# A change to a kernel

A Trainium2 kernel in raw Bass. Each change is traced through the code before it is run; then its result is given, and at the end why.

## The inputs

From the reference program:

~~~python
kernel_name = 'mk_conv_attn_hybrid_d2_conv_nhwc128_81caf2'
~~~

The reference program's inputs, by name, type and shape:

~~~text
x: float32 [2, 64, 64, 128]
L0_conv_W_in: float32 [512, 128]
L0_conv_conv_w: float32 [256, 1, 3, 3]
L0_conv_conv_b: float32 [256]
L0_conv_x_proj_w: float32 [4, 40, 256]
L0_conv_dt_proj_w: float32 [4, 256, 8]
L0_conv_dt_proj_b: float32 [4, 256]
L0_conv_A_logs: float32 [1024, 16]
L0_conv_Ds: float32 [1024]
L0_conv_ln_w: float32 [256]
L0_conv_ln_b: float32 [256]
L0_conv_W_out: float32 [128, 256]
L1_attn_W: float32 [384, 128]
L1_attn_b: float32 [384]
L1_ffn_sigma: float32 [16]
L1_ffn_phi: float32 [4096, 16]
L1_ffn_M_u: float32 [4, 3, 128, 128]
L1_ffn_M_phi_plus: float32 [4, 16, 128, 128]
L1_ffn_M_phi_minus: float32 [4, 16, 128, 128]
L1_ffn_log_weights: float32 [4]
L1_ffn_gumbel: float32 [4]
~~~

## The kernel

This version passes the check below. Parts that the changes do not touch are left out, as marked.

~~~python
from contextlib import ExitStack
import concourse.bass as bass
import numpy as np
from concourse import mybir
fp32 = mybir.dt.float32
fp32r = mybir.dt.float32r
ALU = mybir.AluOpType
ACT = mybir.ActivationFunctionType
ds = bass.ds
P = 128
NB, H, W, C = 2, 64, 64, 128
T = H * W
DI = 256
DT2 = DI // P
NK, NS, NR = 4, 16, 8
WIN = 16
L = 512
# ... lines 18 to 23 stand in the diff
    if order == 0:
        v = view[:, ds(group * 1024, 1024)].rearrange("p (w i j) -> p i w j", w=4, i=WIN)
        return v[:, half * 8:half * 8 + 8]
    v = view.rearrange("p (w x) -> p w x", w=4)[:, :, ds(group * 256, 256)]
    v = v.rearrange("p w (j i) -> p i w j", j=WIN)
    return v[:, half * 8:half * 8 + 8]
def start_counts(nc, semaphores):
    with nc.Block() as block:
        @block.sync
        def _(sp):
            for x in semaphores:
                for one in x if isinstance(x, list) else [x]:
                    sp.sem_inc(one, START)
def constants(nc, m, io):
    with ExitStack() as ctx:
        sb = lambda n, s, d=fp32: ctx.enter_context(nc.sbuf_tensor(n, s, d))
# ... lines 40 to 49 left out
        ps = [ctx.enter_context(nc.psum_tensor(f"wps{i}", [P, 512], fp32)) for i in range(8)]
# ... lines 51 to 149 left out
        def _(pe):
# ... lines 151 to 171 left out
            last.then_inc(multiplied, 1)
            for i in range(NK * DT2):
                last = pe.transpose(ps[2 + i // 4][0:NR, (i % 4) * P:(i % 4) * P + P], dtp[:, i, :], m.ident[:, :])
            last.then_inc(multiplied, 1)
# ... lines 176 to 182 stand in the diff
        w_conv = sb("w_conv_in", [P, 2, DT2, 9, P], fp32r)
# ... lines 184 to 192 stand in the diff
        block = ctx.enter_context(nc.Block())
        NG = H // WIN
        def rows(r):
            return x_ch[:, 2 * L * r:2 * L * r + 2 * L].rearrange("p (i j) -> p i j", j=W)
# ... lines 197 to 199 left out
        def _(sp):
            x_b = io["x"][ds(b, 1), :, :].rearrange("b (t p) c -> p (b t) c", p=P)
            for i in range(4):
                sp.dma_start(x_tok[:, 8 * i:8 * i + 8, :], x_b[:, 8 * i:8 * i + 8, :]).then_inc(s["x_in"][i], 16)
# ... lines 204 to 222 stand in the diff
        def _(pe):
            for c in range(NCH):
                if c % 2 == 0:
                    pe.wait_ge(s["x_in"][c // 2], START + b * 16 + 16)
                if c >= 2:
                    pe.wait_ge(s["x_ch"], START + b * NCH + (c - 1))
                for i in range(4):
                    last = pe.transpose(pt[c % 2][:, i * P:i * P + P], x_tok[:, 4 * c + i, :], m.ident[:, :])
                last.then_inc(s["x_t"], 1)
            pe.wait_ge(s["w_in"], START + b * 16 + 16)
            pe.wait_ge(s["gn"], START + b * 5 + 1)
# ... lines 234 to 240 stand in the diff
                        pe.wait_ge(s["gated"], START + b * 17 + g * 4 + (2 * half + t))
                        for tap in range(9):
                            di, dj = divmod(tap, 3)
# ... lines 244 to 257 stand in the diff
                act.wait_ge(s["x_t"], START + b * NCH + (c + 1))
                act.copy(x_ch[:, c * L:c * L + L], pt[c % 2][:, :]).then_inc(s["x_ch"], 1)
            act.wait_ge(s["gn"], START + b * 5 + 4)
            act.activation(dev[:, 3:4], dev[:, 2:3], ACT.Sqrt, bias=m.eps[:, 0:1]).then_inc(s["gn_sqrt"], 1)
            act.sem_inc(s["gated"], 1)
# ... lines 263 to 269 stand in the diff
                        src = pc[t][:, :].rearrange("p (i w j) -> p i w j", i=8, w=4)
                        act.activation(scan_order(m.s1[:, t, :], 0, g, half), src, ACT.Silu,
                                       bias=m.conv_b[:, t:t + 1])
                        act.activation(scan_order(m.s2[:, t, :], 1, g, half), src, ACT.Silu,
# ... lines 274 to 280 stand in the diff
            dve.memset(low[:, :, :].bitcast(fp32), 0.0).then_inc(s["padded"], 1)
            for c in range(NCH):
                dve.wait_ge(s["x_ch"], START + b * NCH + (c + 1))
                dve.bn_stats(stats[:, c, :], x_ch[:, c * L:c * L + L]).then_inc(s["stats"], 1)
            dve.wait_ge(s["stats"], START + b * NCH + NCH)
# ... lines 286 to 299 left out
            def centre(r):
                dve.tensor_scalar(rows(r), rows(r), dev[:, 5:6], dev[:, 4:5], ALU.subtract,
                                  ALU.mult).then_inc(s["centred"], 1)
            def keep_low(r):
                dve.wait_ge(s["high"], START + b * NG + (r + 1))
                dve.tensor_tensor(inner(low, r), rows(r), inner(high, r).bitcast(fp32),
                                  ALU.subtract).then_inc(s["normed"], 2 if r == NG - 1 else 1)
            centre(0)
            for r in range(NG):
# ... lines 309 to 314 stand in the diff
    "read_out", "summed", "y_kept", "y_turned", "y_added", "y_begun",
]
def scan_semaphores(nc, ctx):
    return {n: ctx.enter_context(nc.semaphore("s_" + n)) for n in SCAN_SEMAPHORES}
class Chunk:
    def __init__(self, b, k, i, place, parity, first=False, last=False):
        self.k, self.parity, self.first, self.last = k, parity, first, last
        self.g = b * (NK * NCH) + (i + k * NCH)
        self.q = b * (NK * NCH * NS) + (i * NS + k * NCH * NS)
        self.start = place == 0
        self.backward = k >= 2
        self.at = (i * -L + (NCH - 1) * L) if self.backward else i * L
def chunk_stream(eng, b, body):
    for k in range(NK):
        after = Chunk(b, k + 1, 0, 0, 0) if k + 1 < NK else None
        head = Chunk(b, k, 0, 0, 0, first=k == 0)
        tail = Chunk(b, k, NCH - 1, NCH - 1, 1, last=k == NK - 1)
        body(head, Chunk(b, k, 1, 1, 1))
        with eng.Fori(0, (NCH - 2) // 2) as j:
            odd, even = (Chunk(b, k, j * 2 + 1, 1, 1), Chunk(b, k, j * 2 + 2, 2, 0))
# ... lines 335 to 351 stand in the diff
        state = sb("state", [P, 4, DT2, L])
# ... lines 353 to 382 stand in the diff
                at = 2 * d * NB4 * P * P
                src = m.diag_dram[c.parity, at:at + 2 * NB4 * P * P].rearrange("(n p q) -> p n q", n=2 * NB4, p=P)
                sp.dma_start(diag[:, d % 2, :, :, :].rearrange("p n i q -> p (n i) q"), src).then_inc(
                    s[f"diag_in{d % 2}"], 16)
            def widen_c(c, group):
                if not (c.first and group < 2):
                    sp.wait_ge(s["read_out"], START + c.q + (4 * group - 4))
                rows = m.c_dram[c.parity, 4 * group:4 * group + 4, :].rearrange("n l -> (n l)").partition_broadcast(P)
                sp.dma_start(c_wide[:, group % 2, :, :].rearrange("p n l -> p (n l)"), rows).then_inc(
# ... lines 392 to 398 stand in the diff
                    load_diag(c, 1)
# ... lines 400 to 406 stand in the diff
                if nxt:
                    sp.wait_ge(s["c_stored"], START + nxt.g * 32 + 32)
                    load_diag(nxt, 0)
                    widen_c(nxt, 0)
                    load_diag(nxt, 1)
                    widen_c(nxt, 1)
# ... lines 413 to 449 stand in the diff
                elif n % 4 == 1:
                    pe.wait_ge(s[f"diag_in{n // 4 % 2}"], START + c.g * 32 + (16 * (n // 8) + 16))
                for t in range(DT2):
                    if not (c.first and n < 2):
# ... lines 454 to 461 left out
                    last.then_inc(s["driven"], 1)
            def sum_y(c, n):
                if n == 0:
                    pe.wait_ge(s["y_kept"], START + c.g)
                pe.wait_ge(s["read_out"], START + c.q + (n + 1))
# ... lines 467 to 471 left out
                last.then_inc(s["summed"], 1)
            def turn_y(c, t):
                if t == 0:
                    pe.wait_ge(s["y_kept"], START + c.g + 1)
                    pe.wait_ge(s["step_max"], START + c.g * 2 + (2 if c.last else 6 if c.following else 4))
                    pe.wait_ge(s["b_kept"], START + c.g + (1 if c.last else 2))
                else:
                    pe.wait_ge(s["y_added"], START + c.g * 2 + 1)
                for i in range(NB4):
                    last = pe.transpose(p_b[:, i * P:i * P + P], y_tok[:, i, t * P:t * P + P], m.ident[:, :])
# ... lines 482 to 493 stand in the diff
                    if not c.first and n in (6, 7):
# ... lines 495 to 508 stand in the diff
                    if n >= 3:
                        sum_y(c, n - 3)
                    elif not c.first:
                        sum_y(Before(c), NS + n - 3)
                if c.last:
                    sum_y(c, NS - 3)
                    sum_y(c, NS - 2)
                    sum_y(c, NS - 1)
                    turn_y(c, 0)
                    turn_y(c, 1)
# ... lines 519 to 550 stand in the diff
                    act.wait_ge(s["x_kept"], START + c.g * 2 + 2)
                if not (c.first and n < 2):
                    act.wait_ge(s["driven"], START + c.q * 2 + (2 * n - 2))
                for i in range(NB4):
                    last = act.activation(scaled[:, i, :], xu_tok[:, c.parity, i, :], ACT.Copy,
                                          scale=b_tok[:, c.parity, i, n:n + 1])
                last.then_inc(s["scaled"], 1)
            def decays(c, n, t):
                if n == 0:
                    act.wait_ge(s["step"], START + c.g + 1)
                if not (c.first and n < 2):
# ... lines 562 to 589 stand in the diff
                        decays(c, n, 1)
                    times_b(c, 2)
                for n in range(NS):
                    of, at = following(c, nxt, n + 2)
                    if of:
                        decays(of, at, 0)
                        decays(of, at, 1)
                    of, at = following(c, nxt, n + 3)
                    if of and at % 2 == 0:
                        times_b(of, at)
# ... lines 600 to 619 stand in the diff
                    pool.wait_ge(s[f"c_in{n // 4 % 2}"], START + c.g * 32 + (16 * (n // 8) + 16))
                if not (c.first and n < 4):
                    pool.wait_ge(s["summed"], START + c.q + (n - 3))
                wide = c_wide[:, n // 4 % 2, n % 4, :].unsqueeze(1).broadcast_to([P, DT2, L])
                pool.tensor_tensor(read[:, n % 4, :, :], state[:, n % 4, :, :], wide,
                                   ALU.mult).then_inc(s["read_out"], 1)
                end = 0 if c.backward else L - 1
# ... lines 627 to 649 stand in the diff
                if t == 0:
                    if not (c.first and n < 4):
                        dve.wait_ge(s["read_out"], START + c.q + (n - 3))
                        dve.wait_ge(s["carried"], START + c.g * ODD + (n // 2 - 1))
                dve.tensor_tensor_scan(flip(state[:, n % 4, t, :], c), flip(decay[:, n % 2, t, :], c),
                                       flip(p_drive[:, n % 2, t, :], c), 0.0 if c.start else carry[:, n, t:t + 1],
                                       ALU.mult, ALU.add).then_inc(s["scanned"], 1)
# ... lines 657 to 663 stand in the diff
                    column = (c.at // W)
                    y = m.y[:, t, :].rearrange("p (h w) -> p w h", w=W)[:, ds(column, L // H), :]
# ... lines 666 to 681 stand in the diff
                    add_y(c, 1)
            chunk_stream(dve, b, body)
class Before:
    def __init__(self, c):
        self.g, self.q, self.first = c.g + -1, c.q + -NS, False
        self.last, self.following = False, not c.last
        self.last = False
        self.k = c.k - 1 if c.start else c.k
        self.backward = self.k >= 2
        if c.start:
            self.at = 0 if self.backward else (NCH - 1) * L
        else:
            self.at = c.at + (L if self.backward else -L)
# ... lines 695 to 698 left out
def out_semaphores(nc, ctx):
    return {n: ctx.enter_context(nc.semaphore("o_" + n)) for n in OUT_SEMAPHORES}
def norm_and_project(nc, m, io, b):
    s = m.sem_c
    RING = 4
    with ExitStack() as ctx:
        sb = lambda n, sh, d=fp32: ctx.enter_context(nc.sbuf_tensor(n, sh, d))
        ps = lambda n, sh: ctx.enter_context(nc.psum_tensor(n, sh, fp32))
        gate = sb("gate_in", [P, 2, DT2, 2 * L])
# ... lines 708 to 720 left out
        def half(tile, c):
# ... lines 722 to 736 left out
        def _(pe):
# ... lines 738 to 752 left out
            def project(c):
                pe.wait_ge(s["gated"], START + n0 + (c + 1))
                if c >= 2:
                    pe.wait_ge(s["added"], START + n0 + (c - 1))
                for i in range(4):
                    for t in range(DT2):
                        last = pe.matmul(p_out[c % 2][:, i, :], work[:, c % RING, t, i * P:i * P + P], m.w_o[:, t, :],
                                         start=t == 0, stop=t == DT2 - 1)
                last.then_inc(s["product"], 1)
# ... lines 762 to 769 left out
        def _(act):
# ... lines 771 to 782 left out
            def affine(c):
                act.wait_ge(s["scaled"], START + n0 + (c + 1))
                for t in range(DT2):
                    last = act.activation(work[:, c % RING, t, :], centred[:, c % RING, t, :], ACT.Identity,
                                          bias=m.ln_b[:, t:t + 1], scale=m.ln_w[:, t:t + 1])
# ... lines 788 to 805 left out
        def _(dve):
# ... lines 807 to 813 left out
            def scale(c):
# ... lines 815 to 834 left out
NEAR = 256
VECTORS = 8
BASE, DIFF, NBLK = 16, 28, 42
GROUPS = [
# ... lines 839 to 846 left out
CHUNKS = (2, 3, 1, 0)
# ... lines 848 to 867 left out
def columns(name, vector, lag):
    at = BEGIN.get(name, 0)
# ... lines 870 to 876 left out
def attention_and_taps(nc, m, io, t_out_dram):
    NBLK = T // L
    with ExitStack() as ctx:
        sb = lambda n, sh, d=fp32: ctx.enter_context(nc.sbuf_tensor(n, sh, d))
        ps = lambda n, sh: ctx.enter_context(nc.psum_tensor(n, sh, fp32))
# ... lines 882 to 972 left out
        def _(pe):
# ... lines 974 to 980 left out
            def project(j, w):
                for b in range(NB):
                    if w == 0:
                        pe.wait_ge(s["n_ch"], 2 * j + b + 1)
                        after(pe, "k", 2 * j)
                    else:
                        pe.wait_ge(s["qk_max"], 4 * j + b + 1)
                    pe.matmul(pq[b][:, :], m.w_attn[:, w, :], n_ch[:, b, :], start=True, stop=True).then_inc(s["qk_mm"], 1)
# ... lines 989 to 1000 left out
            def chunk(j, i):
# ... lines 1002 to 1118 left out
                    pool.tensor_tensor(two[:, m2, :], late_by(2 * m2), late_by(2 * m2 + 1), ALU.add).then_inc(f["summed"], 1)
                pool.tensor_copy(vec[:, 0, :], late_by(0)).then_inc(f["summed"], 1)
                pool.tensor_tensor(vec[:, 1, :], late_by(0), late_by(2), ALU.add).then_inc(f["summed"], 1)
                pool.tensor_tensor(vec[:, 2, :], late_by(0), late_by(4), ALU.add).then_inc(f["summed"], 1)
                pool.tensor_tensor(far[:, 0, :], late_by(4), late_by(6), ALU.add).then_inc(f["summed"], 1)
            def last_sums():
                pool.wait_ge(f["summed"], 8)
                pool.tensor_copy(vec[:, 4, :], two[:, 0, :]).then_inc(f["summed"], 1)
                pool.tensor_tensor(vec[:, 5, :], two[:, 0, :], two[:, 1, :], ALU.add).then_inc(f["summed"], 1)
                pool.tensor_tensor(vec[:, 6, :], two[:, 0, :], two[:, 2, :], ALU.add).then_inc(f["summed"], 1)
                pool.tensor_tensor(far[:, 1, :], two[:, 2, :], two[:, 3, :], ALU.add).then_inc(f["summed"], 1)
                pool.wait_ge(f["summed"], 12)
                pool.tensor_tensor(vec[:, 3, :], vec[:, 1, :], far[:, 0, :], ALU.add).then_inc(f["summed"], 1)
                pool.tensor_tensor(vec[:, 7, :], vec[:, 5, :], far[:, 1, :], ALU.add).then_inc(f["summed"], 1)
# ... lines 1133 to 1300 left out
        sb = lambda n, s, d=fp32: ctx.enter_context(nc.sbuf_tensor(n, s, d))
# ... lines 1302 to 1309 left out
        past = m.acc
        pt = [ctx.enter_context(nc.psum_tensor(f"upt{i}", [P, 512], fp32)) for i in range(4)]
# ... lines 1312 to 1400 left out
def spectral(nc, m, io, out):
    with ExitStack() as keep:
# ... lines 1403 to 1405 left out
        m.taps_dram = nc.dram_tensor("taps_scratch", [VECTORS, 2, KF * 2, HALF + PAD], fp32, kind="Internal").ap()
# ... lines 1407 to 1422 left out
def filter_and_mix(nc, m, io):
    with ExitStack() as ctx:
        sb = lambda n, sh, d=fp32: ctx.enter_context(nc.sbuf_tensor(n, sh, d))
# ... lines 1426 to 1430 left out
        shared = blocks[:, 48:56, :].rearrange("p (r k) c -> p r k c", k=2)
# ... lines 1432 to 1452 left out
        def _(sp):
            def load(name, k):
                at, home = BEGIN.get(name, 0), HOME[name]
                view = window[home][:, :, 0:2 * WIDTH[home]].rearrange("p z (k w) -> p z k w", k=2)
                for v, low, top in RUNS[name]:
                    width = top - low + P + 1
                    for z in range(2):
                        rows = m.taps_dram[v, z][ds(k * 2, 2), :]
# ... lines 1461 to 1496 left out
        def _(pe):
# ... lines 1498 to 1505 left out
            def slot(n, i):
                g, source = divmod(i, 2)
                full, diagonal = GROUPS[g]
# ... lines 1509 to 1514 left out
                for j, (v, lag, blk) in enumerate(full):
                    if i in (16, 18) and v == 1:
                        half = "w" if i == 16 else "v"
# ... lines 1518 to 1574 left out
        def _(dve):
# ... lines 1576 to 1587 left out
            def scale_weights(n, k, kind):
                for r in range(1, FRACS):
                    dve.wait_ge(s["built"], START + n * 8 + (4 * kind + 1 + r))
                    weight = m.frac_filter[:, r, ds(k, 1)]
                    ins = dve.scalar_tensor_tensor(mix_now[:, kind, r, :], m_sum[:, r, :], weight,
# ... lines 1593 to 1616 left out
            def join(n, i):
# ... lines 1618 to 1621 left out
                to = filtered[:, (g - 6) // 2 % 2, source, :, g % 2 * NEAR:g % 2 * NEAR + NEAR]
# ... lines 1623 to 1638 left out
            def add(n, j):
                chunk = CHUNKS[j]
# ... lines 1641 to 1677 left out
def add_and_store(nc, m, out):
    with ExitStack() as ctx:
        sem = lambda n: ctx.enter_context(nc.semaphore("g_" + n))
        tokens = ctx.enter_context(nc.sbuf_tensor("tokens", [P, NB, T // 256, 2, C], fp32))
        bank = [ctx.enter_context(nc.psum_tensor(f"p_out{i}", [P, L], fp32)) for i in range(8)]
# ... lines 1683 to 1688 left out
        def rows(dram, b):
# ... lines 1690 to 1715 left out
        def _(dve):
            for n, (b, chunk, par) in enumerate(order):
# ... lines 1718 to 1721 left out
                dve.tensor_tensor(t, t, bank[n % 8][:, :].rearrange("p (t c) -> p t c", c=C), ALU.add).then_inc(added, 1)
def shifted_rows(rows, first, width):
    return bass.AP(tensor=rows.tensor, offset=rows.offset + first, ap=[[1, P], [HALF + PAD, 2], [1, width]])
# ... lines 1725 to 1734 left out
def program(nc, io, out):
# ... lines 1736 to 1738 left out
    with ExitStack() as ctx:
        sb = lambda n, s, d=fp32: ctx.enter_context(nc.sbuf_tensor(n, s, d))
        sem = lambda n: ctx.enter_context(nc.semaphore(n))
        m.gate_dram = nc.dram_tensor("gate_scratch", [NB, P, DT2, T], fp32, kind="Internal").ap()
        m.t_dram = nc.dram_tensor("token_scratch", [NB, T, C], fp32, kind="Internal").ap()
        m.t2_dram = nc.dram_tensor("attended_scratch", [NB, T, C], fp32, kind="Internal").ap()
        m.diag_dram = nc.dram_tensor("diag_scratch", [2, ODD * NB4 * P * P], fp32, kind="Internal").ap()
        m.c_dram = nc.dram_tensor("c_scratch", [2, NS, L], fp32, kind="Internal").ap()
        m.ident = sb("ident", [P, P])
# ... lines 1748 to 1751 left out
        with ExitStack() as layer0:
            sb0 = lambda n, s, d=fp32: layer0.enter_context(nc.sbuf_tensor(n, s, d))
# ... lines 1754 to 1765 left out
            m.ln_b = sb0("ln_b", [P, DT2])
            m.w_stored = layer0.enter_context(nc.semaphore("w_stored"))
            constants(nc, m, io)
# ... lines 1769 to 1774 stand in the diff
            m.sem_a["x_in"] = [layer0.enter_context(nc.semaphore(f"a_x_in{i}")) for i in range(4)]
            m.sem_a["gate_out"] = [layer0.enter_context(nc.semaphore(f"a_gate_out{i}")) for i in range(2)]
            m.sem_b = scan_semaphores(nc, layer0)
            m.sem_c = out_semaphores(nc, layer0)
            start_counts(nc, [*m.sem_a.values(), *m.sem_b.values(), *m.sem_c.values()])
# ... lines 1780 to 1797 left out
~~~

## The check

Each version is built for the chip and then run in the instruction-level simulator with its race detector on. The run must end, and the outputs must be finite and agree with the reference within bounds. A version can fail by a data race, a semaphore race, a deadlock, NaN or inf, wrong values, a read of memory that it has not written, or a refusal by the build. The simulator fills memory that was never written with NaN and refuses most reads of bytes that still belong to an earlier tile.

## Change 1, to the kernel above

~~~diff
--- before.py
+++ after.py
@@ -18,6 +18,7 @@
 NCH = T // L
 NB4 = L // P
 ODD = NS // 2
+XD = L
 START = 16
 B_ROW, C_ROW = 32, 64
 def scan_order(view, order, group, half):
@@ -176,7 +177,8 @@
 def convolution(nc, m, io, b):
     with ExitStack() as ctx:
         sb = lambda n, s, d=fp32: ctx.enter_context(nc.sbuf_tensor(n, s, d))
-        x_tok = sb("x_tok", [P, T // P, C])
+        x_tok = m.x_tok
+        prep, chunk = Preparation(m), Chunk(b, 0, 0, 0, 0, first=True)
         x_ch = sb("x_ch", [P, T])
         high = sb("padded_high", [P, H + 2, W + 2], fp32r)
         low = sb("padded_low", [P, H + 2, W + 2], fp32r)
@@ -184,9 +186,9 @@
         stats = sb("gn_stats", [P, NCH, 6])
         mv = sb("gn_mv", [P, 2])
         dev = sb("gn_dev", [P, 6])
-        gate = sb("gate_out", [P, 2, DT2, L])
+        gate = m.gate
         s = m.sem_a
-        pt = [ctx.enter_context(nc.psum_tensor(f"pt{i}", [P, L], fp32)) for i in range(2)]
+        pt = [m.p_prep, m.p_b]
         pg = ctx.enter_context(nc.psum_tensor("pg", [P, L], fp32))
         pc = [ctx.enter_context(nc.psum_tensor(f"pc{i}", [P, L], fp32)) for i in range(2)]
         pz = [ctx.enter_context(nc.psum_tensor(f"pz{i}", [P, L], fp32)) for i in range(2)]
@@ -204,19 +206,24 @@
             sp.wait_ge(m.w_stored, 48)
             sp.dma_start(w_conv[:, :, :, :, :].bitcast(fp32).rearrange("p w t a c -> p (w t a c)"),
                          m.w_conv_dram).then_inc(s["w_in"], 16)
-            with sp.Fori(0, NG) as g:
+            for g in range(NG):
                 for half in range(2):
                     sp.wait_ge(s["gated"], START + b * 17 + g * 4 + (2 * half + 3))
-                    sp.dma_start(m.gate_dram[ds(b, 1), :, :, ds(g * 1024 + half * L, L)].rearrange("b p t l -> (b p) t l"),
-                                 gate[:, half, :, :]).then_inc(s["gate_out"][half], 16)
+                    sp.dma_start(m.gate_dram[ds(b, 1), :, :, g * 1024 + half * L:g * 1024 + half * L + L].rearrange("b p t l -> (b p) t l"),
+                                 gate[half]).then_inc(s["gate_out"][half], 16)
+                if g == 1:
+                    prep.store_rows(sp, nc, chunk)
         @block.gpsimd
         def _(pool):
-            with pool.Fori(0, NG) as g:
+            for g in range(NG):
                 for t in range(DT2):
                     pool.wait_ge(s["gated"], START + b * 17 + g * 4 + (4 + t))
-                    piece = ds(g * 1024, 1024)
+                    piece = slice(g * 1024, g * 1024 + 1024)
                     pool.tensor_tensor(m.y[:, t, piece], m.s1[:, t, piece],
-                                       m.d_skip[:, 8 + t:9 + t].broadcast_to([P, 1024]), ALU.mult)
+                                       m.d_skip[:, 8 + t:9 + t].broadcast_to([P, 1024]),
+                                       ALU.mult).then_inc(m.sem_b["y_begun"], 1)
+                if g == 1:
+                    prep.step_times_u(pool, chunk)
             for half in range(2):
                 pool.wait_ge(s["gate_out"][half], START + b * 64 + 64)
         @block.tensor
@@ -234,7 +241,7 @@
             pe.matmul(pg[:, 0:1], m.group[:, :], mv[:, 0:1], start=True, stop=True).then_inc(s["gn_mm"], 1)
             pe.wait_ge(s["gn"], START + b * 5 + 3)
             pe.matmul(pg[:, 0:1], m.group[:, :], dev[:, 1:2], start=True, stop=True).then_inc(s["gn_mm"], 1)
-            with pe.Fori(0, NG) as g:
+            for g in range(NG):
                 pe.wait_ge(s["normed"], START + b * (NG + 1) + (g + 2))
                 for half in range(2):
                     for t in range(DT2):
@@ -244,14 +251,25 @@
                             for w, x in ((0, high), (0, low), (1, high)):
                                 last = pe.matmul(pc[t][:, :].rearrange("p (i j) -> p i j", j=W),
                                                  w_conv[:, w, t, tap, :],
-                                                 x[:, ds(g * WIN + (8 * half + di), 8), dj:dj + W],
+                                                 x[:, g * WIN + 8 * half + di:g * WIN + 8 * half + di + 8, dj:dj + W],
                                                  start=tap == 0 and w == 0 and x is high, stop=tap == 8 and w == 1)
                         last.then_inc(s["conv_mm"], 1)
                         for w, x in ((0, high), (0, low), (1, high)):
                             last = pe.matmul(pz[t][:, :].rearrange("p (i j) -> p i j", j=W), m.w_z[:, w, t, :],
-                                             x[:, ds(g * WIN + (8 * half + 1), 8), 1:1 + W],
+                                             x[:, g * WIN + 8 * half + 1:g * WIN + 8 * half + 9, 1:1 + W],
                                              start=w == 0 and x is high, stop=w == 1)
                         last.then_inc(s["gate_mm"], 1)
+                        unit = 4 * g + 2 * half + t
+                        if unit == 5:
+                            pe.wait_ge(s["gated"], START + b * 17 + 5)
+                            prep.project(pe, chunk)
+                        if unit == 6:
+                            prep.step_product(pe, chunk, 0)
+                            prep.step_product(pe, chunk, 1)
+                        if unit == 7:
+                            prep.turn_b(pe, chunk)
+                        if unit in (11, 12):
+                            prep.turn_x(pe, chunk, unit - 11)
         @block.scalar
         def _(act):
             for c in range(NCH):
@@ -263,7 +281,7 @@
             for r in range(NG):
                 act.wait_ge(s["centred"], START + b * NG + (r + 1))
                 act.copy(inner(high, r), rows(r)).then_inc(s["high"], 1)
-            with act.Fori(0, NG) as g:
+            for g in range(NG):
                 for half in range(2):
                     for t in range(DT2):
                         act.wait_ge(s["conv_mm"], START + b * 16 + g * 4 + (2 * half + t + 1))
@@ -274,7 +292,19 @@
                                        bias=m.conv_b[:, t:t + 1])
                         act.wait_ge(s["gate_mm"], START + b * 16 + g * 4 + (2 * half + t + 1))
                         act.wait_ge(s["gate_out"][half], START + b * 64 + g * 16)
-                        act.activation(gate[:, half, t, :], pz[t][:, :], ACT.Silu).then_inc(s["gated"], 1)
+                        act.activation(gate[half][:, t, :], pz[t][:, :], ACT.Silu).then_inc(s["gated"], 1)
+                        unit = 4 * g + 2 * half + t
+                        if unit == 5:
+                            prep.keep_projection(act, chunk)
+                        if unit == 6:
+                            prep.step_parts(act, chunk)
+                        if unit == 7:
+                            prep.keep_b(act, chunk)
+                            act.preload_act_table_set("natural_log_exp_and_others")
+                            prep.step_exp(act, chunk)
+                            prep.step_ln(act, chunk)
+                        if unit in (11, 12):
+                            prep.keep_x(act, chunk, unit - 11)
         @block.vector
         def _(dve):
             dve.memset(high[:, :, :].bitcast(fp32), 0.0).then_inc(s["padded"], 1)
@@ -309,6 +339,17 @@
                 if r + 1 < NG:
                     centre(r + 1)
                 keep_low(r)
+            def add_second(g, t):
+                dve.wait_ge(s["gated"], START + b * 17 + g * 4 + (4 + t))
+                dve.wait_ge(m.sem_b["y_begun"], START + b * 8 + (2 * g + t + 1))
+                y = m.y[:, t, 1024 * g:1024 * g + 1024].rearrange("p (h w) -> p w h", w=W)
+                x = m.s2[:, t, :].rearrange("p (w h) -> p w h", h=H)[:, :, WIN * g:WIN * g + WIN]
+                dve.scalar_tensor_tensor(y, x, m.d_skip[:, 10 + t:11 + t], y, ALU.mult, ALU.add)
+            for g in range(NG):
+                for t in range(DT2):
+                    add_second(g, t)
+                if g == 1:
+                    prep.finish_step(dve, chunk)
 SCAN_SEMAPHORES = [
     "projected", "xd_kept", "c_stored", "c_in0", "c_in1", "diag_in0", "diag_in1", "b_turned", "b_kept", "step_mm", "step_max",
     "step_abs", "step_exp", "step_ln", "step", "step_u", "x_turned", "x_kept", "scaled", "driven", "decay", "scanned", "carried",
@@ -335,17 +376,114 @@
             body(odd, even)
             body(even, Chunk(b, k, j * 2 + 3, 3, 1))
         body(tail, after)
+def flip(ap, c):
+    return ap[:, ::-1] if c.backward else ap
+def u_of(m, c):
+    return (m.s1 if c.k % 2 == 0 else m.s2)[:, :, ds(c.at, L)]
+class Preparation:
+    def __init__(self, m):
+        self.m, self.s = m, m.sem_b
+    def store_rows(self, sp, nc, c):
+        m, s = self.m, self.s
+        sp.wait_ge(s["xd_kept"], START + c.g + 1)
+        sp.dma_start(m.c_dram[c.parity], m.xd[C_ROW:C_ROW + NS, :]).then_inc(s["c_stored"], 16)
+        image = m.diag_dram[c.parity]
+        diagonals = bass.AP(tensor=image.tensor, offset=image.offset,
+                            ap=[[NB4 * P * P, ODD], [P * P, NB4], [P + 1, P]])
+        rows = m.xd[B_ROW + 1:B_ROW + NS:2, :].rearrange("n (i p) -> n i p", p=P)
+        with nc.allow_non_contiguous_dma(reason="one value to each place of a diagonal"):
+            sp.dma_start(diagonals, rows).then_inc(s["c_stored"], 16)
+    def project(self, pe, c):
+        m, s = self.m, self.s
+        pe.wait_ge(s["x_kept"], START + c.g * 2)
+        for t in range(DT2):
+            last = pe.matmul(m.p_prep[:, :], m.xproj[:, DT2 * c.k + t, :], u_of(m, c)[:, t, :],
+                             start=t == 0, stop=t == DT2 - 1)
+        last.then_inc(s["projected"], 1)
+    def step_product(self, pe, c, t):
+        m, s = self.m, self.s
+        if t == 0:
+            pe.wait_ge(s["xd_kept"], START + c.g + 1)
+        else:
+            pe.wait_ge(s["b_kept"], START + c.g)
+        pe.matmul((m.p_prep, m.p_b)[t][:, :], m.w_dt[0:NR, DT2 * c.k + t, :], m.xd[0:NR, :], start=True,
+                  stop=True).then_inc(s["step_mm"], 1)
+    def turn_b(self, pe, c):
+        m, s = self.m, self.s
+        pe.wait_ge(s["xd_kept"], START + c.g + 1)
+        pe.wait_ge(s["step_max"], START + c.g * 2 + 2)
+        pe.wait_ge(s["y_added"], START + (c.g * 2 + -2))
+        for i in range(NB4):
+            last = pe.transpose(m.p_b[:, i * P:i * P + P], m.xd[:, i * P:i * P + P], m.ident[:, :])
+        last.then_inc(s["b_turned"], 1)
+    def turn_x(self, pe, c, half):
+        m, s = self.m, self.s
+        if half == 0:
+            pe.wait_ge(s["step_u"], START + c.g + 1)
+        else:
+            pe.wait_ge(s["x_kept"], START + c.g * 2 + 1)
+        for i in range(2):
+            for t in range(DT2):
+                at = (2 * half + i) * P
+                last = pe.transpose(m.p_prep[:, i * DI + t * P:i * DI + t * P + P], m.softplus[:, t, at:at + P],
+                                    m.ident[:, :])
+        last.then_inc(s["x_turned"], 1)
+    def keep_projection(self, act, c):
+        m, s = self.m, self.s
+        act.wait_ge(s["projected"], START + c.g + 1)
+        act.wait_ge(s["step_mm"], START + c.g * 2)
+        act.wait_ge(s["b_turned"], START + c.g)
+        act.wait_ge(s["c_stored"], START + c.g * 32)
+        act.copy(m.xd[:, :], m.p_prep[:, :]).then_inc(s["xd_kept"], 1)
+    def keep_b(self, act, c):
+        m, s = self.m, self.s
+        act.wait_ge(s["b_turned"], START + c.g + 1)
+        rows = m.p_b[:, :].rearrange("p (i r) -> p i r", r=P)[:, :, B_ROW:B_ROW + NS]
+        act.copy(m.b_tok[:, c.parity, :, :], rows).then_inc(s["b_kept"], 1)
+    def step_parts(self, act, c):
+        m, s = self.m, self.s
+        if not c.first:
+            act.wait_ge(s["decay"], START + c.q * 2 + -2 * NS)
+        act.wait_ge(s["x_turned"], START + c.g * 2)
+        for t in range(DT2):
+            act.wait_ge(s["step_mm"], START + c.g * 2 + (t + 1))
+            bias = m.dt_b[:, DT2 * c.k + t:DT2 * c.k + t + 1]
+            bank = (m.p_prep, m.p_b)[t]
+            act.activation(m.softplus[:, t, :], bank[:, :], ACT.Abs, bias=bias).then_inc(s["step_abs"], 1)
+            act.activation(m.step[:, c.parity, t, :], bank[:, :], ACT.Relu, bias=bias).then_inc(s["step_max"], 1)
+    def step_exp(self, act, c):
+        m, s = self.m, self.s
+        act.wait_ge(s["step_abs"], START + c.g * 2 + 2)
+        act.activation(m.softplus[:, :, :], m.softplus[:, :, :], ACT.Exp, scale=-1.0).then_inc(s["step_exp"], 1)
+    def step_ln(self, act, c):
+        m, s = self.m, self.s
+        act.wait_ge(s["step_exp"], START + c.g + 1)
+        act.activation(m.softplus[:, :, :], m.softplus[:, :, :], ACT.Ln, bias=1.0).then_inc(s["step_ln"], 1)
+    def keep_x(self, act, c, half):
+        m, s = self.m, self.s
+        act.wait_ge(s["x_turned"], START + c.g * 2 + (half + 1))
+        if not c.first:
+            act.wait_ge(s["scaled"], START + c.g * ODD + -ODD)
+            act.wait_ge(s["driven"], START + c.q * 2 + -2 * NS)
+        act.copy(m.xu_tok[:, c.parity, 2 * half:2 * half + 2, :],
+                 m.p_prep[:, :].rearrange("p (i d) -> p i d", d=DI)).then_inc(s["x_kept"], 1)
+    def finish_step(self, dve, c):
+        m, s = self.m, self.s
+        dve.wait_ge(s["step_ln"], START + c.g + 1)
+        dve.tensor_tensor(m.step[:, c.parity, :, :], m.step[:, c.parity, :, :], m.softplus,
+                          ALU.add).then_inc(s["step"], 1)
+    def step_times_u(self, pool, c):
+        m, s = self.m, self.s
+        pool.wait_ge(s["step"], START + c.g + 1)
+        pool.tensor_tensor(m.softplus, m.step[:, c.parity, :, :], u_of(m, c), ALU.mult).then_inc(s["step_u"], 1)
 def scans(nc, m, b):
     s = m.sem_b
     with ExitStack() as ctx:
         sb = lambda n, sh, d=fp32: ctx.enter_context(nc.sbuf_tensor(n, sh, d))
         ps = lambda n, sh: ctx.enter_context(nc.psum_tensor(n, sh, fp32))
-        xd = sb("xd", [P, L])
-        b_tok = sb("b_tok", [P, 2, NB4, NS])
+        prep = Preparation(m)
+        xu_tok, step, b_tok, p_b = m.xu_tok, m.step, m.b_tok, m.p_b
         c_wide = sb("c_wide", [P, 2, 4, L])
-        step = sb("step", [P, 2, DT2, L])
-        shared = sb("shared", [P, DT2 * L])
-        xu_tok = sb("xu_tok", [P, 2, NB4, DI])
         scaled = sb("scaled_x", [P, NB4, DI])
         diag = sb("diag_b", [P, 2, 2, NB4, P])
         decay = sb("decay", [P, 2, DT2, L])
@@ -353,30 +491,13 @@
         read = sb("read", [P, 4, DT2, L])
         y_tok = sb("y_tok", [P, NB4, DI])
         carry = sb("carry", [P, NS, DT2])
-        p_prep = ps("p_prep", [P, L])
-        p_b = ps("p_b", [P, L])
         p_drive = ps("p_drive", [P, 2, DT2, L])
         p_y = ps("p_y", [P, NB4, DI])
-        softplus = shared[:, :].rearrange("p (t l) -> p t l", t=DT2)
-        step_u = shared[:, :].rearrange("p (t l) -> p t l", t=DT2)
         block = ctx.enter_context(nc.Block())
-        def u_of(c):
-            return (m.s1 if c.k % 2 == 0 else m.s2)[:, :, ds(c.at, L)]
-        def flip(ap, c):
-            return ap[:, ::-1] if c.backward else ap
         def following(c, nxt, n):
             return (c, n) if n < NS else (nxt, n - NS)
         @block.sync
         def _(sp):
-            def store_rows(c):
-                sp.wait_ge(s["xd_kept"], START + c.g + 1)
-                sp.dma_start(m.c_dram[c.parity], xd[C_ROW:C_ROW + NS, :]).then_inc(s["c_stored"], 16)
-                image = m.diag_dram[c.parity]
-                diagonals = bass.AP(tensor=image.tensor, offset=image.offset,
-                                    ap=[[NB4 * P * P, ODD], [P * P, NB4], [P + 1, P]])
-                rows = xd[B_ROW + 1:B_ROW + NS:2, :].rearrange("n (i p) -> n i p", p=P)
-                with nc.allow_non_contiguous_dma(reason="one value to each place of a diagonal"):
-                    sp.dma_start(diagonals, rows).then_inc(s["c_stored"], 16)
             def load_diag(c, d):
                 if not (c.first and d < 2):
                     sp.wait_ge(s["driven"], START + c.q * 2 + (8 * d - 8))
@@ -392,7 +513,6 @@
                     s[f"c_in{group % 2}"], 16)
             def body(c, nxt):
                 if c.first:
-                    store_rows(c)
                     sp.wait_ge(s["c_stored"], START + c.g * 32 + 32)
                     load_diag(c, 0)
                     widen_c(c, 0)
@@ -400,7 +520,7 @@
                     widen_c(c, 1)
                 load_diag(c, 2)
                 if nxt:
-                    store_rows(nxt)
+                    prep.store_rows(sp, nc, nxt)
                 widen_c(c, 2)
                 load_diag(c, 3)
                 widen_c(c, 3)
@@ -413,37 +533,6 @@
             chunk_stream(sp, b, body)
         @block.tensor
         def _(pe):
-            def project(c):
-                pe.wait_ge(s["x_kept"], START + c.g * 2)
-                for t in range(DT2):
-                    last = pe.matmul(p_prep[:, :], m.xproj[:, DT2 * c.k + t, :], u_of(c)[:, t, :],
-                                     start=t == 0, stop=t == DT2 - 1)
-                last.then_inc(s["projected"], 1)
-            def turn_b(c):
-                pe.wait_ge(s["xd_kept"], START + c.g + 1)
-                pe.wait_ge(s["step_max"], START + c.g * 2 + 2)
-                pe.wait_ge(s["y_added"], START + (c.g * 2 + -2))
-                for i in range(NB4):
-                    last = pe.transpose(p_b[:, i * P:i * P + P], xd[:, i * P:i * P + P], m.ident[:, :])
-                last.then_inc(s["b_turned"], 1)
-            def step_product(c, t):
-                if t == 0:
-                    pe.wait_ge(s["xd_kept"], START + c.g + 1)
-                else:
-                    pe.wait_ge(s["b_kept"], START + c.g)
-                pe.matmul((p_prep, p_b)[t][:, :], m.w_dt[0:NR, DT2 * c.k + t, :], xd[0:NR, :], start=True,
-                          stop=True).then_inc(s["step_mm"], 1)
-            def turn_x(c, half):
-                if half == 0:
-                    pe.wait_ge(s["step_u"], START + c.g + 1)
-                else:
-                    pe.wait_ge(s["x_kept"], START + c.g * 2 + 1)
-                for i in range(2):
-                    for t in range(DT2):
-                        at = (2 * half + i) * P
-                        last = pe.transpose(p_prep[:, i * DI + t * P:i * DI + t * P + P], step_u[:, t, at:at + P],
-                                            m.ident[:, :])
-                last.then_inc(s["x_turned"], 1)
             def drive(c, n):
                 if n % 2 == 0:
                     pe.wait_ge(s["scaled"], START + c.g * ODD + (n // 2 + 1))
@@ -482,12 +571,6 @@
                 last.then_inc(s["y_turned"], 1)
             def body(c, nxt):
                 if c.first:
-                    project(c)
-                    step_product(c, 0)
-                    step_product(c, 1)
-                    turn_b(c)
-                    turn_x(c, 0)
-                    turn_x(c, 1)
                     drive(c, 0)
                     drive(c, 1)
                 for n in range(NS):
@@ -495,14 +578,14 @@
                         turn_y(Before(c), n - 6)
                     if nxt:
                         if n == 0:
-                            project(nxt)
+                            prep.project(pe, nxt)
                         if n == 2:
-                            step_product(nxt, 0)
-                            step_product(nxt, 1)
+                            prep.step_product(pe, nxt, 0)
+                            prep.step_product(pe, nxt, 1)
                         if n == 9:
-                            turn_b(nxt)
+                            prep.turn_b(pe, nxt)
                         if n in (10, 11):
-                            turn_x(nxt, n - 10)
+                            prep.turn_x(pe, nxt, n - 10)
                     of, at = following(c, nxt, n + 2)
                     if of:
                         drive(of, at)
@@ -519,32 +602,6 @@
             chunk_stream(pe, b, body)
         @block.scalar
         def _(act):
-            def keep_projection(c):
-                act.wait_ge(s["projected"], START + c.g + 1)
-                act.wait_ge(s["step_mm"], START + c.g * 2)
-                act.wait_ge(s["b_turned"], START + c.g)
-                act.wait_ge(s["c_stored"], START + c.g * 32)
-                act.copy(xd[:, :], p_prep[:, :]).then_inc(s["xd_kept"], 1)
-            def keep_b(c):
-                act.wait_ge(s["b_turned"], START + c.g + 1)
-                rows = p_b[:, :].rearrange("p (i r) -> p i r", r=P)[:, :, B_ROW:B_ROW + NS]
-                act.copy(b_tok[:, c.parity, :, :], rows).then_inc(s["b_kept"], 1)
-            def step_parts(c):
-                if not c.first:
-                    act.wait_ge(s["decay"], START + c.q * 2 + -2 * NS)
-                act.wait_ge(s["x_turned"], START + c.g * 2)
-                for t in range(DT2):
-                    act.wait_ge(s["step_mm"], START + c.g * 2 + (t + 1))
-                    bias = m.dt_b[:, DT2 * c.k + t:DT2 * c.k + t + 1]
-                    bank = (p_prep, p_b)[t]
-                    act.activation(softplus[:, t, :], bank[:, :], ACT.Abs, bias=bias).then_inc(s["step_abs"], 1)
-                    act.activation(step[:, c.parity, t, :], bank[:, :], ACT.Relu, bias=bias).then_inc(s["step_max"], 1)
-            def step_exp(c):
-                act.wait_ge(s["step_abs"], START + c.g * 2 + 2)
-                act.activation(softplus[:, :, :], softplus[:, :, :], ACT.Exp, scale=-1.0).then_inc(s["step_exp"], 1)
-            def step_ln(c):
-                act.wait_ge(s["step_exp"], START + c.g + 1)
-                act.activation(softplus[:, :, :], softplus[:, :, :], ACT.Ln, bias=1.0).then_inc(s["step_ln"], 1)
             def times_b(c, n):
                 if n == 0:
                     act.wait_ge(s["b_kept"], START + c.g + 1)
@@ -562,28 +619,14 @@
                     act.wait_ge(s["scanned"], START + c.q * 2 + (2 * n - 4 + t + 1))
                 act.activation(decay[:, n % 2, t, :], step[:, c.parity, t, :], ACT.Exp,
                                scale=m.a_neg[:, DT2 * c.k + t, n:n + 1]).then_inc(s["decay"], 1)
-            def keep_x(c, half):
-                act.wait_ge(s["x_turned"], START + c.g * 2 + (half + 1))
-                if not c.first:
-                    act.wait_ge(s["scaled"], START + c.g * ODD + -ODD)
-                    act.wait_ge(s["driven"], START + c.q * 2 + -2 * NS)
-                act.copy(xu_tok[:, c.parity, 2 * half:2 * half + 2, :],
-                         p_prep[:, :].rearrange("p (i d) -> p i d", d=DI)).then_inc(s["x_kept"], 1)
             def keep_y(c):
                 act.wait_ge(s["summed"], START + c.q + NS)
                 act.wait_ge(s["y_turned"], START + c.g * 2)
                 act.copy(y_tok[:, :, :], p_y[:, :, :]).then_inc(s["y_kept"], 1)
             act.preload_act_table_set("natural_log_exp_and_others")
-            preparation = {1: keep_projection, 4: step_parts, 11: keep_b}
+            preparation = {1: prep.keep_projection, 4: prep.step_parts, 11: prep.keep_b}
             def body(c, nxt):
                 if c.first:
-                    keep_projection(c)
-                    step_parts(c)
-                    keep_b(c)
-                    step_exp(c)
-                    step_ln(c)
-                    keep_x(c, 0)
-                    keep_x(c, 1)
                     times_b(c, 0)
                     for n in range(2):
                         decays(c, n, 0)
@@ -600,20 +643,17 @@
                     if n == 3 and not c.first:
                         keep_y(Before(c))
                     if nxt and n in preparation:
-                        preparation[n](nxt)
+                        preparation[n](act, nxt)
                     if nxt and n == 6:
-                        step_exp(nxt)
-                        step_ln(nxt)
+                        prep.step_exp(act, nxt)
+                        prep.step_ln(act, nxt)
                     if nxt and n in (10, 12):
-                        keep_x(nxt, n // 2 - 5)
+                        prep.keep_x(act, nxt, n // 2 - 5)
                 if c.last:
                     keep_y(c)
             chunk_stream(act, b, body)
         @block.gpsimd
         def _(pool):
-            def step_times_u(c):
-                pool.wait_ge(s["step"], START + c.g + 1)
-                pool.tensor_tensor(step_u, step[:, c.parity, :, :], u_of(c), ALU.mult).then_inc(s["step_u"], 1)
             def times_c(c, n):
                 pool.wait_ge(s["scanned"], START + c.q * 2 + (2 * n + 2))
                 if n % 4 == 0:
@@ -627,23 +667,13 @@
                 if n % 2:
                     pool.tensor_copy(carry[:, n - 1:n + 1, :], state[:, n % 4 - 1:n % 4 + 1, :, end]).then_inc(s["carried"], 1)
             def body(c, nxt):
-                if c.first:
-                    step_times_u(c)
                 for n in range(NS):
                     times_c(c, n)
                     if nxt and n == 8:
-                        step_times_u(nxt)
+                        prep.step_times_u(pool, nxt)
             chunk_stream(pool, b, body)
         @block.vector
         def _(dve):
-            def begin_y(t):
-                y = m.y[:, t, :].rearrange("p (h w) -> p w h", w=W)
-                dve.scalar_tensor_tensor(y, m.s2[:, t, :].rearrange("p (w h) -> p w h", h=H), m.d_skip[:, 10 + t:11 + t], y,
-                                         ALU.mult, ALU.add).then_inc(s["y_begun"], 1)
-            def finish_step(c):
-                dve.wait_ge(s["step_ln"], START + c.g + 1)
-                dve.tensor_tensor(step[:, c.parity, :, :], step[:, c.parity, :, :], softplus,
-                                  ALU.add).then_inc(s["step"], 1)
             def scan(c, n, t):
                 dve.wait_ge(s["driven"], START + c.q * 2 + (2 * n + t + 1))
                 dve.wait_ge(s["decay"], START + c.q * 2 + (2 * n + t + 1))
@@ -657,7 +687,6 @@
             def add_y(c, t):
                 dve.wait_ge(s["y_turned"], START + c.g * 2 + (t + 1))
                 dve.wait_ge(s["y_added"], START + c.g * 2 + t)
-                dve.wait_ge(s["y_begun"], START + b * 2 + 2)
                 if c.k % 2 == 0:
                     y, p = m.y[:, t, ds(c.at, L)], p_b[:, :]
                 else:
@@ -666,16 +695,12 @@
                     p = p_b[:, :].rearrange("p (w h) -> p w h", h=H)
                 dve.tensor_tensor(y, y, p, ALU.add).then_inc(s["y_added"], 1)
             def body(c, nxt):
-                if c.first:
-                    begin_y(0)
-                    finish_step(c)
-                    begin_y(1)
                 for n in range(NS):
                     scan(c, n, 0)
                     if n in (7, 9) and not c.first:
                         add_y(Before(c), n // 2 - 3)
                     if nxt and n == 8:
-                        finish_step(nxt)
+                        prep.finish_step(dve, nxt)
                     scan(c, n, 1)
                 if c.last:
                     add_y(c, 0)
@@ -1769,6 +1794,20 @@
             m.s1 = sb0("s1", [P, DT2, T])
             m.s2 = sb0("s2", [P, DT2, T])
             m.y = sb0("y", [P, DT2, T])
+            ready = sb0("chunk_ready", [P, XD + 2 * NB4 * NS + 10 * L])
+            m.x_tok = ready[:, 0:T // P * C].rearrange("p (t c) -> p t c", c=C)
+            parts, at = [], 0
+            for size in (XD, 4 * L, 2 * L, 4 * L, 2 * NB4 * NS):
+                parts.append(ready[:, at:at + size])
+                at += size
+            m.xd = parts[0]
+            m.step = parts[1].rearrange("p (r t l) -> p r t l", r=2, t=DT2)
+            m.softplus = parts[2].rearrange("p (t l) -> p t l", t=DT2)
+            m.xu_tok = parts[3].rearrange("p (r i d) -> p r i d", r=2, i=NB4)
+            m.b_tok = parts[4].rearrange("p (r i n) -> p r i n", r=2, i=NB4)
+            m.gate = [m.step[:, 1], m.xu_tok[:, 1].rearrange("p (t i) d -> p t (i d)", t=DT2)]
+            m.p_prep = layer0.enter_context(nc.psum_tensor("p_prep", [P, L], fp32))
+            m.p_b = layer0.enter_context(nc.psum_tensor("p_b", [P, L], fp32))
             names = ["x_ch", "x_t", "gn", "gn_mm", "gn_sqrt", "normed", "gated", "conv_mm", "gate_mm",
                      "padded", "stats", "centred", "high", "w_in"]
             m.sem_a = {n: layer0.enter_context(nc.semaphore("a_" + n)) for n in names}
~~~

### Trace

1. The diff, hunk by hunk.
   - `XD = L` is new.
   - Convolution takes `x_tok`, `gate` and `pt` from `m`, and makes `prep` and `chunk`.
   - The SP, Pool, PE and ACT loops over `g` are unrolled. Preparation of chunk 0 goes in at `g == 1` and at units 5, 6, 7, 11 and 12. Pool's product now increments `y_begun`.
   - DVE gains `add_second(g, t)` and `finish_step`.
   - `Preparation`, `flip` and `u_of` move to module level. `scans` loses its own buffers, the two banks, the first-chunk preparation, `begin_y` and the `y_begun` wait.
   - `program` adds `chunk_ready`, its views, `p_prep` and `p_b`.

2. Columns of `ready`: xd 0:512, step 512:2560, softplus 2560:3584, xu_tok 3584:5632, b_tok 5632:5760. The declared width is 512 + 128 + 5120 = 5760, which fits. `x_tok` is 0:4096. `gate[0]` is step parity 1, 1536:2560. `gate[1]` is xu_tok parity 1, 4608:5632. Chunk 0 has parity 0 and writes 0:512, 512:1536, 2560:3584, 3584:4608 and b_tok, so the gates and the preparation are disjoint.

3. Can `gate[0]` or `xd` overwrite `x_tok` while PE still transposes it? ACT waits `x_t` for every chunk before its later work, and each count sits on that chunk's last transpose. Matmuls complete in order, so the reads are finished.

4. Space. In convolution, 16384 + 8192 bytes go and 23040 come. In scans, 2048 + 512 + 8192 + 4096 + 8192 = 23040 go and 23040 come. PSUM in convolution is 2 + 1 + 2 + 2 = 7 banks, and in scans 2 + 4 + 2 = 8. `constants` takes eight banks but precedes the new pair. `norm_and_project` now has six banks left; its full list is left out, so nothing is concluded.

5. Does PE's preparation cycle with ACT? At unit 5 PE waits `gated` START+5, which is the ACT seed plus units 0 to 3. All of group 0 of `s1` is then written, and `u_of` reads columns 0:512. ACT `keep_projection` after unit 5 waits `projected`, which PE has issued. PE unit 6 waits `xd_kept` 1, and ACT `step_parts` waits `step_mm` 1 and 2. PE unit 7 `turn_b` waits `step_max` 2, and ACT then runs `keep_b`, `step_exp` and `step_ln`. No circle up to here.

6. Units 11 and 12: `turn_x(0)` waits `step_u` 1. Pool gives it after its `g == 1` products, having waited `step` 1 from DVE. DVE waits `step_ln` 1, which ACT gave at unit 7. `turn_x(1)` at unit 12 waits `x_kept` 1, given by ACT at unit 11. ACT at unit 12 waits `x_turned` 2. It progresses.

7. Banks: `p_prep` and `p_b` last served as `pt`. PE's wait on `gn` follows the statistics of all of `x_ch`, hence ACT's copies out of both banks. Projection therefore does not meet an unfinished bank read. `step_product(0)` overwrites `p_prep` only after `xd_kept`, and `turn_b` overwrites `p_b` after both `step_max` counts.

8. `y_begun` now rises 8 per `b`; DVE waits `START + b * 8 + (2 * g + t + 1)`. For g=0, t=0 that is 17; for g=3, t=1 it is 24 when b=0. Counts agree with Pool's order of products. The y slice 1024g:1024g+1024 is exactly the Pool `piece`. The scans wait for `y_begun` is removed, but DVE's later `add_y` comes after the convolution block, so the counts themselves are sound.

9. `add_second` also reads `s2`. Which columns? `m.s2[:, t, :].rearrange("p (w h) -> p w h", h=H)[:, :, WIN * g:WIN * g + WIN]` gives flat columns w*64 + h, for w 0..63 and h 16g..16g+15. At g=0: 0..15, 64..79, 128..143, 192..207, 256..271, and so on to 4032..4047.

10. What has ACT written in `s2` by then? `scan_order(m.s2[:, t, :], 1, g, half)` splits into four runs of 1024 and takes `ds(group * 256, 256)` in each. Group 0 writes 0..255, 1024..1279, 2048..2303 and 3072..3327. Columns 256..271 belong to group 1, 512..527 to group 2, 768..783 to group 3. So each `add_second(g, t)` reads columns of all four groups, three quarters of them outside group g.

11. Does some wait cover them? DVE waits `gated` START + 4 for g=0, t=0, which is units 0 to 2 finished: group 0 only. `y_begun` 17 follows the same `gated` value on Pool. Neither waits for ACT's group 1, 2 or 3. The removed `begin_y` ran in `scans`, after all sixteen units, and read the whole of `s2`; that ordering is what is lost. In the other direction, ACT's group 1 writes wait on `conv_mm`, `gate_mm` and `gate_out`, none from DVE, so read and write are also unordered.

12. Which comes first in time at b=0? Between the gate activation of unit 3 and the `s2` write of unit 4 for t=0, PE must provide unit 4's 27 convolution matmuls. PE may start these earlier, since it needs only `gated` 4 for `pc[0]`. Group 2 and 3 columns (512.., 768..) need units 8 to 15, each with 30 matmuls of 512 columns. DVE's first `add_second` needs only `gated` 4 and one Pool product, so it reads 512..527 long before unit 8. At g=0 those bytes of `s2` have never been written under that name. They hold NaN, or bytes of a tile from `constants`.

13. Last trip: at g=3, t=1 all groups are written, so only the earlier trips fault. For b=1 the old `s2` of b=0 would be read, giving stale values, but b=0 is met first.

14. Weighing: the buffer views, counts and preparation chain close. The fault is `add_second(0, 0)` reading `s2` columns of groups 1 to 3. The read of unwritten bytes should be met as it executes; the unordered ACT write of the same columns comes later and is the rival report (a data race), with NaN in `m.y` the third. Forecast: the first failure is the read of unwritten `s2`.

Verdict before the run: it reads memory that it has not written, or goes out of bounds (chance of passing: 3 in 100).

### Result

The version read memory that it had not written, or went out of bounds.

~~~text
RuntimeError: Attempt to read data for sbuf tensor s2 (id: 33) accessed memory that's potentially conflicting with
  - w_conv (line 40, 
~~~

## Trying a fix

Steps 9 to 11 found it: the message's tensor `s2` (id 33) is read before it is fully written; line 40 belongs to `w_conv`, likely in `constants`, and the text is cut. `add_second` must wait for all groups, with `finish_step` ahead of it, since `turn_x` depends on that.

~~~diff
--- before.py
+++ after.py
@@ -341,14 +341,13 @@
                 keep_low(r)
             def add_second(g, t):
-                dve.wait_ge(s["gated"], START + b * 17 + g * 4 + (4 + t))
+                dve.wait_ge(s["gated"], START + b * 17 + (16 + t))
                 dve.wait_ge(m.sem_b["y_begun"], START + b * 8 + (2 * g + t + 1))
                 y = m.y[:, t, 1024 * g:1024 * g + 1024].rearrange("p (h w) -> p w h", w=W)
                 x = m.s2[:, t, :].rearrange("p (w h) -> p w h", h=H)[:, :, WIN * g:WIN * g + WIN]
                 dve.scalar_tensor_tensor(y, x, m.d_skip[:, 10 + t:11 + t], y, ALU.mult, ALU.add)
+            prep.finish_step(dve, chunk)
             for g in range(NG):
                 for t in range(DT2):
                     add_second(g, t)
-                if g == 1:
-                    prep.finish_step(dve, chunk)
 SCAN_SEMAPHORES = [
     "projected", "xd_kept", "c_stored", "c_in0", "c_in1", "diag_in0", "diag_in1", "b_turned", "b_kept", "step_mm", "step_max",
~~~

Count 16 + t includes the seed and the last unit of plane t, so every `s2` column of that plane is written. `finish_step` waits only for `step_ln`, given at unit 7, so units 11 and 12 still get `step_u` and no circle forms. The `y_begun` counts and buffer sizes stay as they were. The remaining risk is a second fault in the shared buffers or left-out code that this read hid; it looks small. Chance of passing: 85 in 100.

The patched version passed the check.

The run confirms that the two edits together pass; neither was tested alone, and the patched version was not run on a chip. The patch cures the fault: each `add_second` slice needs all four groups of `s2`. It gives up running the adds of groups 0 to 2 beside later units, except that `add_second(0, 0)` can still run beside unit 15, and keeps them all in the convolution block. With `XD = L` added, line 40 of the changed file is the `sb = lambda` line of `constants`, so the message places `w_conv` there.

## Why change 1 failed

The check's rule decides: most reads may not touch bytes that still belong to an earlier tile, and the simulator refused this one. The waits together, or a barrier, have to cover the producer of every operand that another engine writes, and here `s2` is filled in another order than `y`. Formerly `begin_y` read all of `s2` in `scans`, after the convolution block. A chip would be harmed (not run): stale `s2` values would enter `m.y`. For the group 3 columns this is certain in the adds of groups 0 and 1, because unit 12 follows `turn_x(0)`, which waits through `step_u` and `step` for those adds.

The trace in hindsight. The trace's forecast was right, and steps 9 to 11 decided it. Step 12 left open NaN or bytes of a `constants` tile; the message settles that it is an earlier tensor's bytes. Step 13 is too narrow: at g=3 the trip with t=0 is sound too, since `gated` START+16 is the seed plus units 0 to 14, all of that plane.

The rival fault, ACT's later `s2` writes unordered against the DVE read, is absent in the patched version, where the wait follows the last write of the plane. Step 14 is too wide in calling the write of all the same columns unordered: for `add_second(0, 0)` that holds for groups 1 and 2, while the group 3 writes are ordered after its read. Step 7 rests partly on left-out lines, since the `gn` increments are not printed. Step 4 left the banks of `norm_and_project` open for the same reason; the passing run closes that question.

To carry over. When a whole-tensor pass is cut into pieces that run beside the producer, list the flat columns that each piece reads and the columns the producer has written by the awaited count, for every operand, since two operands may be filled in different orders.
